# A change to a kernel

A Trainium2 kernel in raw Bass. Each change is traced through the code before it is run; then its result is given, and at the end why.

## The inputs

From the reference program:

~~~python
kernel_name = 'mk_cond_seq_d1_seqx_r8_de44b3'
~~~

The reference program's inputs, by name, type and shape:

~~~text
x: float32 [8, 128, 256]
pos_BxS: int32 [8, 128]
cond_2048: float32 [8, 256]
L0_cond_ln1_w: float32 [256]
L0_cond_ln1_tw: float32 [256, 256]
L0_cond_ln2_w: float32 [256]
L0_cond_ln2_tw: float32 [256, 256]
L0_cond_Wq: float32 [256, 256]
L0_cond_Wk: float32 [32, 256]
L0_cond_Wv: float32 [32, 256]
L0_cond_Wo: float32 [256, 256]
L0_cond_Wg: float32 [1024, 256]
L0_cond_Wu: float32 [1024, 256]
L0_cond_Wd: float32 [256, 1024]
~~~

## The kernel

This version passes the check below. Parts that the changes do not touch are left out, as marked.

~~~python
from contextlib import ExitStack
import numpy as np
import concourse.bass as bass
from concourse import mybir
F32 = mybir.dt.float32
F32R = mybir.dt.float32r
I32 = mybir.dt.int32
ALU = mybir.AluOpType
ACT = mybir.ActivationFunctionType
AX = mybir.AxisListType
P = 128
B, S, D = 8, 128, 256
HEADS, HD = 8, 32
INTER = 1024
EPS = 1e-6
ROPE_BASE = 10000.0
T = B * S
KT = D // P
QKV = HEADS * HD + 2 * HD
NR = HEADS + 1
HALF = HD // 2
PAIRS = B // 2
HT = T // 2
HB = B // 2
IT = INTER // P
WIDE = 512
SCALE = float(np.float32(1.0) / np.sqrt(np.float32(HD)))
TWO_PI = 2.0 * np.pi
def _cut(x, bits):
    e = np.floor(np.log2(x)) - (bits - 1)
    return float(np.floor(x / 2.0 ** e) * 2.0 ** e)
# ... lines 32 to 34 left out
ROUND = 1.5 * 2.0 ** 23
COARSE = 256.0
PI_LOW = float(np.nextafter(np.float32(np.pi), np.float32(0)))
C_COND, C_LN1, C_LN2, C_FREQ = 0, KT * B, KT * B + KT, KT * B + 2 * KT
C_SMALL = C_FREQ + HALF
C_IDENT, C_MASK, C_SEL = 0, P, P + HEADS
C_CONST = C_SEL + 2 * P
CHUNKS = 1 + 3 * (IT // 2)
W_RING = 6
WARM_UPS = (9, 7, 2)
STACK = 3
KD = STACK * HD
QK_RING = 4
TAB_STEPS = 13
POOL_WEIGHTS = (1, 2, 2, 2, 2, 1, 0, 0)
SIN_TABLE = "trig_and_small"
MROWS = 2 * 2 * HEADS
def block_program(nc, smalls, pos, x_t, tw1, tw2, wqkv, weights, consts, out_t):
    with ExitStack() as ctx:
        def sb(name, shape, dt=F32):
            return ctx.enter_context(nc.sbuf_tensor(name, shape, dt))
        def sem(name):
            return ctx.enter_context(nc.semaphore(name))
        small = sb("small", [P, C_SMALL])
        pos_i = sb("pos_i", [P, B], I32)
        const = sb("const", [P, C_CONST])
# ... lines 61 to 66 left out
        w_l = sb("w_l", [P, CHUNKS, WIDE], F32R)
        ones = sb("ones", [P, P])
        eps = sb("eps", [P, 1])
        sel = sb("sel", [MROWS, 2, P], F32R)
        gain1 = sb("gain1", [P, KT, B])
        gain2 = sb("gain2", [P, KT, B])
        norm = sb("norm", [P, KT, HT])
# ... lines 74 to 84 left out
        turned = sb("turned", [P, 2, NR, HD])
        parts = sb("parts", [P, 2, NR, STACK, HD], F32R)
        v = sb("v", [P, B, HD])
        q_t = sb("q_t", [KD, QK_RING, HEADS, S], F32R)
        k_t = sb("k_t", [KD, QK_RING, S], F32R)
        top = sb("top", [P, 2, 2, HEADS])
        top_parts = sb("top_parts", [P, 2, 2, 2, HEADS], F32R)
        top_t = sb("top_t", [MROWS, 2, S])
        top_rows = sb("top_rows", [MROWS, 2, HEADS, S], F32R)
        prob = sb("prob", [P, 2, HEADS, S])
        sum_ln = sb("sum_ln", [P, KT * S])
        sum_inv = sb("sum_inv", [P, 2, KT * S])
# ... lines 97 to 104 left out
        def bank(name):
            return ctx.enter_context(nc.psum_tensor(name, [P, WIDE], F32))
        a_ring = [bank(f"a_ring{i}") for i in range(2)]
        v_ring = [bank(f"v_ring{i}") for i in range(2)]
        s_ring = [bank(f"s_ring{i}") for i in range(2)]
        qkv_bank = bank("qkv_bank")
        pv_bank = bank("pv_bank")
        ld_small, ld_pos, ld_tw1, ld_tw2 = sem("ld_small"), sem("ld_pos"), sem("ld_tw1"), sem("ld_tw2")
        ld_x = [sem(f"ld_x{i}") for i in range(PAIRS)]
        ld_wqkv, ld_const = sem("ld_wqkv"), sem("ld_const")
        ld_w = [sem(f"ld_w{i}") for i in range(W_RING)]
        ones_ready, eps_ready, sel_ready = sem("ones_ready"), sem("eps_ready"), sem("sel_ready")
        scale1_done, scale2_done, gain1_ready, gain2_ready = sem("scale1_done"), sem("scale2_done"), sem("gain1_ready"), sem("gain2_ready")
        tab_step = sem("tab_step")
        trig_ready, table_ready = sem("trig_ready"), sem("table_ready")
        sq_ready, ss_done, ln1_ready, rstd1_ready = sem("sq_ready"), sem("ss_done"), sem("ln1_ready"), sem("rstd1_ready")
        xg_ready, xh_ready, xl_ready = sem("xg_ready"), sem("xh_ready"), sem("xl_ready")
        xl_late_ready = sem("xl_late_ready")
        wqkvh_ready, wqkvl_ready = sem("wqkvh_ready"), sem("wqkvl_ready")
        wh_ready, wl_ready = sem("wh_ready"), sem("wl_ready")
        qkv_done, qkv_read = sem("qkv_done"), sem("qkv_read")
        rope_step = sem("rope_step")
        turned_ready, hi_ready, lo_ready = sem("turned_ready"), sem("hi_ready"), sem("lo_ready")
        a_full, a_free = sem("a_full"), sem("a_free")
        v_full, v_free = sem("v_full"), sem("v_free")
        top_hi, top_ready, rows_ready, top_t_ready = sem("top_hi"), sem("top_ready"), sem("rows_ready"), sem("top_t_ready")
        s_full, s_free = sem("s_full"), sem("s_free")
        pv_done, sumln_ready, suminv_ready, ctxn_ready, ctxh_ready, ctxl_ready = (
            sem("pv_done"), sem("sumln_ready"), sem("suminv_ready"), sem("ctxn_ready"), sem("ctxh_ready"), sem("ctxl_ready"))
        wo1_done, x2_ready = sem("wo1_done"), sem("x2_ready")
        sq2_ready, xg2_ready, rstd2_ready = sem("sq2_ready"), sem("xg2_ready"), sem("rstd2_ready")
        h2_ready, h2h_ready, h2l_ready = sem("h2_ready"), sem("h2h_ready"), sem("h2l_ready")
        acth_ready, actl_ready = sem("acth_ready"), sem("actl_ready")
        down_done = sem("down_done")
        y_ready, stored = sem("y_ready"), sem("stored")
        ident = const[:, C_IDENT:C_IDENT + P]
        def toks(b, n=1):
            return slice(b * S, (b + n) * S)
        def half(h):
            return slice(h * HT, (h + 1) * HT)
        def gate_chunk(i):
            return 1 + 3 * (i // 2)
        def qkv_of(b):
            return {1: s_ring[1], 2: s_ring[0]}.get(b, qkv_bank)
        def pv_of(b):
            return qkv_bank if b == B - 1 else pv_bank
        A_ORDER, V_ORDER = [], []
        for s in range(B):
            A_ORDER += [("k", s), ("q", s, 0)]
            if s % 2 == 0 and s >= 2:
                A_ORDER.append(("top", s // 2 - 1))
            A_ORDER.append(("q", s, 1))
            V_ORDER += [("s1", s, 0), ("s1", s, 1)]
        A_ORDER += [("top", PAIRS - 1), ("ss", 0)]
        V_ORDER += [("wo", 0, 0), ("wo", 0, 1)]
# ... lines 160 to 164 left out
                    A_ORDER.append(("ss", 1))
        A_AT = {k: n for n, k in enumerate(A_ORDER)}
        V_AT = {k: n for n, k in enumerate(V_ORDER)}
        block = ctx.enter_context(nc.Block())
        @block.sync
        def _(sp):
            sp.dma_start(small[:, :], smalls).then_inc(ld_small, 16)
            sp.dma_start(tw1_s[:, :, :], tw1.rearrange("(k p) n -> p k n", p=P)).then_inc(ld_tw1, 16)
            xd = x_t.rearrange("(k p) n -> p k n", p=P)
            for p in range(PAIRS):
                sp.dma_start(x[:, :, toks(2 * p, 2)], xd[:, :, toks(2 * p, 2)]).then_inc(ld_x[p], 16)
                if p == 0:
                    sp.dma_start(wqkv_s[:, :, :], wqkv.rearrange("(k p) n -> p k n", p=P)).then_inc(ld_wqkv, 16)
            sp.dma_start(const[:, :], consts).then_inc(ld_const, 16)
            sp.dma_start(tw2_s[:, :, :], tw2.rearrange("(k p) n -> p k n", p=P)).then_inc(ld_tw2, 16)
            for n in range(CHUNKS):
                if n >= W_RING:
                    sp.wait_ge(wl_ready, n - W_RING + 1)
                sp.dma_start(w_s[:, n % W_RING, :], weights[:, n, :]).then_inc(ld_w[n % W_RING], 16)
            od = out_t.rearrange("(k p) n -> p k n", p=P)
            for h in range(2):
                for m in range(KT):
                    sp.wait_ge(y_ready, KT * h + m + 1)
                    sp.dma_start(od[:, m, half(h)], x[:, m, half(h)]).then_inc(stored, 16)
            sp.wait_ge(stored, 16 * 2 * KT)
        @block.tensor
        def _(pe):
            def a_slot(key):
                n = A_AT[key]
                if n >= 2:
                    pe.wait_ge(a_free, n - 1)
                return a_ring[n % 2]
            def v_slot(key):
                n = V_AT[key]
                if n >= 2:
                    pe.wait_ge(v_free, n - 1)
                return v_ring[n % 2]
            def three_pass(dst, pairs, first=True, last=True):
                terms = [t for wh, wl, xh, xl in pairs for t in ((wh, xh), (wh, xl), (wl, xh))]
                for n, (w, d) in enumerate(terms):
                    mm = pe.matmul(dst, w, d, start=first and n == 0, stop=last and n == len(terms) - 1)
                return mm
            def scales(tw, ld, dst, done):
                pe.wait_ge(ld, 16)
                for m in range(KT):
                    for k in range(KT):
                        mm = pe.matmul(dst[:, m * B:(m + 1) * B], tw[:, k, m * P:(m + 1) * P],
                                       small[:, C_COND + k * B:C_COND + (k + 1) * B], start=k == 0, stop=k == KT - 1)
                mm.then_inc(done, 1)
            def project(b):
                pe.wait_ge(xh_ready, b // 2 + 1)
                if b < 2:
                    pe.wait_ge(xl_ready, 1)
                else:
                    pe.wait_ge(xl_late_ready, b // 2)
                if b >= 3:
                    pe.wait_ge(qkv_read, 1 if b == 3 else b)
                dst = qkv_of(b)[:, 0:QKV]
                terms = [t for k in range(KT) for t in (
                    (norm_h[:, k, toks(b)], wqkv_h[:, k, :]), (norm_l[:, k, toks(b)], wqkv_h[:, k, :]),
                    (norm_h[:, k, toks(b)], wqkv_l[:, k, :]))]
                for n, (w, d) in enumerate(terms):
                    mm = pe.matmul(dst, w, d, start=n == 0, stop=n == len(terms) - 1)
                mm.then_inc(qkv_done, 1)
            def turn_key(b):
                pe.wait_ge(hi_ready, 2 * (b + 1))
                pe.wait_ge(lo_ready, 2 * (b + 1))
                dst = a_slot(("k", b))
                pe.transpose(dst[0:KD, 0:S], parts[:, b % 2, HEADS, :, :].rearrange("p a d -> p (a d)").bitcast(F32),
                             ident).then_inc(a_full, 1)
            def turn_queries(b, g):
                dst = a_slot(("q", b, g))
                for j in range(4):
                    mm = pe.transpose(dst[0:KD, j * S:(j + 1) * S],
                                      parts[:, b % 2, 4 * g + j, :, :].rearrange("p a d -> p (a d)").bitcast(F32), ident)
                mm.then_inc(a_full, 1)
            def scores(b, g):
                pe.wait_ge(a_free, A_AT[("q", b, g)] + 1)
                dst = v_slot(("s1", b, g))
                for j in range(4):
                    mm = pe.matmul(dst[:, j * S:(j + 1) * S], q_t[:, b % QK_RING, 4 * g + j, :], k_t[:, b % QK_RING, :],
                                   start=True, stop=True)
                mm.then_inc(v_full, 1)
            def turn_top(p):
                pe.wait_ge(top_ready, p + 1)
                dst = a_slot(("top", p))
                pe.transpose(dst[0:MROWS, 0:S],
                             top_parts[:, p % 2, :, :, :].rearrange("p a b h -> p (a b h)").bitcast(F32),
                             ident).then_inc(a_full, 1)
            def scores_t(b, g):
                pe.wait_ge(rows_ready, b // 2 * 2 + g + 1)
                n = 2 * b + g
                if n >= 2:
                    pe.wait_ge(s_free, n - 1)
                elif n == 0:
                    pe.wait_ge(qkv_read, 3)
                dst = s_ring[n % 2][:, :]
                heads = slice(4 * g, 4 * g + 4)
                pe.matmul(dst, k_t[:, b % QK_RING, :], q_t[:, b % QK_RING, heads, :].rearrange("p h t -> p (h t)"),
                          start=True, stop=False)
                pe.matmul(dst, sel[:, b % 2, :], top_rows[:, b // 2 % 2, heads, :].rearrange("p h t -> p (h t)"),
                          start=False, stop=True).then_inc(s_full, 1)
            def values(b):
                pe.wait_ge(s_free, 2 * b + 2)
                if b == B - 1:
                    pe.wait_ge(qkv_read, B)
                elif b >= 1:
                    pe.wait_ge(ctxn_ready, b)
                for n, w in enumerate((v[:, b, :], ones[:, 0:HD])):
                    for t in range(KT):
                        for j in range(4):
                            at = n * KT * S + t * S
                            mm = pe.matmul(pv_of(b)[HD * j:HD * (j + 1), at:at + S], w, prob[:, b % 2, 4 * t + j, :],
                                           start=True, stop=True, tile_position=(0, HD * j))
                mm.then_inc(pv_done, 1)
            def out_project(h, m):
                pe.wait_ge(wl_ready, 1)
                pe.wait_ge(ctxh_ready, HB * (h + 1))
                pe.wait_ge(ctxl_ready, HB * (h + 1))
                dst = pv_of(B - 2 + m) if h else v_slot(("wo", h, m))
                cols = [slice(k * D + m * P, k * D + (m + 1) * P) for k in range(KT)]
                three_pass(dst[:, :], [(w_h[:, 0, cols[k]], w_l[:, 0, cols[k]], ctx_h[:, k, half(h)], ctx_l[:, k, half(h)])
                                       for k in range(KT)]).then_inc(wo1_done if h else v_full, 1)
            def sum_squares(h):
                dst = a_slot(("ss", h))
                for k in range(KT):
                    pe.wait_ge(sq2_ready, KT * h + k + 1)
                    mm = pe.matmul(dst[:, :], ones[:, :], square[:, k, :], start=k == 0, stop=k == KT - 1)
                mm.then_inc(a_full, 1)
# ... lines 294 to 303 left out
            def down(h, i):
# ... lines 305 to 310 left out
                if i == 0 and h == 1:
                    pe.wait_ge(y_ready, KT)
                for m in range(KT):
                    r = slice(i % 2 * D + m * P, i % 2 * D + (m + 1) * P)
                    mm = three_pass(s_ring[m][:, :], [(w_h[:, chunk, r], w_l[:, chunk, r], act_h[:, n % 3, :], act_l[:, n % 3, :])],
                                    first=i == 0, last=i == IT - 1)
                mm.then_inc(down_done, 1)
            def warm_up(n):
                for _ in range(n):
                    pe.matmul(s_ring[0][:, 0:P], ones[:, :], ones[:, :], start=True, stop=True)
            def first_squares(p):
                pe.wait_ge(sq_ready, p + 1)
                for b in range(2):
                    for k in range(KT):
                        mm = pe.matmul(pv_bank[:, 2 * p + b:2 * p + b + 1], square[:, k, toks(2 * (p % 2) + b)], ones[:, 0:1],
                                       start=k == 0, stop=k == KT - 1)
                mm.then_inc(ss_done, 1)
            pe.wait_ge(ones_ready, 1)
            warm_up(WARM_UPS[0])
            pe.wait_ge(ld_small, 16)
            scales(tw1_s, ld_tw1, v_ring[0], scale1_done)
            warm_up(WARM_UPS[1])
            pe.wait_ge(wqkvh_ready, 1)
            pe.wait_ge(wqkvl_ready, 1)
            project(0)
            first_squares(0)
            project(1)
            scales(tw2_s, ld_tw2, v_ring[1], scale2_done)
            first_squares(1)
            warm_up(WARM_UPS[2])
            pe.wait_ge(ld_const, 16)
            for s in range(B):
                turn_key(s)
                turn_queries(s, 0)
                if s == 3:
                    pe.wait_ge(sel_ready, 1)
                if s >= 3:
                    scores_t(s - 3, 0)
                if s % 2 == 0 and s >= 2:
                    turn_top(s // 2 - 1)
                turn_queries(s, 1)
                if s >= 3:
                    scores_t(s - 3, 1)
                if s == 0:
                    project(2)
                    first_squares(2)
                    pe.wait_ge(gain1_ready, KT)
                    pe.wait_ge(gain2_ready, KT)
                if s == 2:
# ... lines 360 to 362 left out
                    project(s + 2)
                if s == 3:
                    pe.wait_ge(ln1_ready, PAIRS)
                if s >= 3:
                    values(s - 3)
                scores(s, 1)
            out_project(0, 0)
            turn_top(PAIRS - 1)
            scores_t(B - 3, 0)
# ... lines 372 to 396 left out
        def _(act_e):
            act_e.dma_start(pos_i[:, :], pos).then_inc(ld_pos, 16)
            def copy(dst, src):
                return nc.scalar.activation(dst, src, ACT.Copy)
            def cut_x(p):
                act_e.wait_ge(xg_ready, p + 1)
                copy(norm_h[:, :, toks(2 * p, 2)], norm[:, :, toks(2 * (p % 2), 2)]).then_inc(xh_ready, 1)
            def square_x(p):
                act_e.wait_ge(ld_x[p], 16)
                if p >= 2:
                    act_e.wait_ge(ss_done, p - 1)
                nc.scalar.activation(square[:, :, toks(2 * (p % 2), 2)], x[:, :, toks(2 * p, 2)], ACT.Square).then_inc(sq_ready, 1)
            def cut_weight(n):
                act_e.wait_ge(ld_w[n % W_RING], 16 * (n // W_RING + 1))
                copy(w_h[:, n, :], w_s[:, n % W_RING, :]).then_inc(wh_ready, 1)
            def take(key):
                n = A_AT[key]
                act_e.wait_ge(a_full, n + 1)
                return a_ring[n % 2]
            def take_key(b):
                if b >= QK_RING:
                    act_e.wait_ge(s_full, 2 * (b - QK_RING) + 2)
                src = take(("k", b))
                copy(k_t[:, b % QK_RING, :], src[0:KD, 0:S]).then_inc(a_free, 1)
            def take_queries(b, g):
                src = take(("q", b, g))
                copy(q_t[:, b % QK_RING, 4 * g:4 * g + 4, :],
                     src[0:KD, :].rearrange("p (h t) -> p h t", h=4)).then_inc(a_free, 1)
            def take_top(p):
                src = take(("top", p))
                if p >= 2:
                    act_e.wait_ge(rows_ready, 2 * (p - 1))
                nc.scalar.activation(top_t[:, p % 2, :], src[0:MROWS, 0:S], ACT.Copy).then_inc(a_free, 1)
            def exps(b, g):
                if b >= 2 and g == 0:
                    act_e.wait_ge(pv_done, b - 1)
                n = 2 * b + g
                act_e.wait_ge(s_full, n + 1)
                nc.scalar.activation(prob[:, b % 2, 4 * g:4 * g + 4, :], s_ring[n % 2][:, :].rearrange("p (h t) -> p h t", h=4),
                                     ACT.Exp, scale=SCALE).then_inc(s_free, 1)
            def invert_sums(b):
                act_e.wait_ge(pv_done, b + 1)
                if b >= 1:
                    act_e.wait_ge(suminv_ready, b)
                nc.scalar.activation(sum_ln[:, :], pv_of(b)[:, KT * S:2 * KT * S], ACT.Ln).then_inc(sumln_ready, 1)
                act_e.wait_ge(sumln_ready, b + 1)
                if b >= 2:
                    act_e.wait_ge(ctxn_ready, b - 1)
                nc.scalar.activation(sum_inv[:, b % 2, :], sum_ln[:, :], ACT.Exp, scale=-1.0).then_inc(suminv_ready, 1)
            def cut_ctx(b):
                act_e.wait_ge(ctxn_ready, b + 1)
                copy(ctx_h[:, :, toks(b)], ctx_n[:, b % 2, :, :]).then_inc(ctxh_ready, 1)
            def square_x2(h, m):
                if h:
                    act_e.wait_ge(a_full, A_AT[("ss", 0)] + 1)
                    act_e.wait_ge(x2_ready, m + 1)
                else:
                    act_e.wait_ge(ss_done, PAIRS)
                    act_e.wait_ge(v_free, V_AT[("wo", 0, m)] + 1)
                nc.scalar.activation(square[:, m, :], x[:, m, half(h)], ACT.Square).then_inc(sq2_ready, 1)
            def root2(h):
                src = take(("ss", h))
                if h:
                    act_e.wait_ge(h2_ready, KT * h)
                nc.scalar.activation(rstd2[:, :], src[:, :], ACT.Ln, scale=1.0 / D, bias=eps[:, 0:1]).then_inc(a_free, 1)
                act_e.wait_ge(a_free, A_AT[("ss", h)] + 1)
                nc.scalar.activation(rstd2[:, :], rstd2[:, :], ACT.Exp, scale=-0.5).then_inc(rstd2_ready, 1)
            def cut_h2(h):
                for k in range(KT):
                    act_e.wait_ge(h2_ready, KT * h + k + 1)
                    copy(norm_h[:, k, half(h)], norm[:, k, :]).then_inc(h2h_ready, 1)
            def silu(h, i):
                n = h * IT + i
                src = take(("g", h, i))
                if n >= 2:
                    act_e.wait_ge(v_free, V_AT[("u",) + divmod(n - 2, IT)] + 1)
                nc.scalar.activation(gate[:, n % 2, :], src[:, :], ACT.Silu).then_inc(a_free, 1)
            def root1(p):
                act_e.wait_ge(ss_done, p + 1)
                r = slice(2 * p, 2 * p + 2)
                nc.scalar.activation(rms_ln[:, r], pv_bank[:, r], ACT.Ln, scale=1.0 / D, bias=eps[:, 0:1]).then_inc(ln1_ready, 1)
                act_e.wait_ge(ln1_ready, p + 1)
                nc.scalar.activation(rstd1[:, r], rms_ln[:, r], ACT.Exp, scale=-0.5).then_inc(rstd1_ready, 1)
            def cut_weights(n):
                for i in range(n):
                    if chunk[0] < CHUNKS:
                        cut_weight(chunk[0])
                        chunk[0] += 1
# ... lines 485 to 501 left out
            for s in range(B):
                if s >= 4:
                    invert_sums(s - 4)
                take_key(s)
                take_queries(s, 0)
                if s % 2 == 0 and s >= 2:
                    take_top(s // 2 - 1)
                if s >= 3:
                    exps(s - 3, 0)
                take_queries(s, 1)
                if s >= 3:
                    exps(s - 3, 1)
                if s >= 4:
                    cut_ctx(s - 4)
# ... lines 516 to 518 left out
                if s == 1:
                    square_x(3)
                    cut_x(3)
                    act_e.wait_ge(ld_const, 16)
                    copy(sel[:, :, :], const[0:MROWS, C_SEL:C_SEL + 2 * P].rearrange("p (b n) -> p b n", b=2)).then_inc(sel_ready, 1)
                if s == 2:
                    root1(3)
                cut_weights(2 if s else 1)
# ... lines 527 to 556 left out
        def _(dve):
            ve = nc.vector
            table = [0]
            def tab(ins):
                table[0] += 1
                ins.then_inc(tab_step, 1)
                dve.wait_ge(tab_step, table[0])
            def count_turns(count_scale):
                tab(ve.tensor_scalar(turns[:, :, :], angle[:, :, :], count_scale, ROUND, ALU.mult, ALU.add))
                tab(ve.tensor_scalar(turns[:, :, :], turns[:, :, :], -ROUND, None, ALU.add))
            def take_turns(unit):
                for part in (PI_1, PI_2, PI_3):
                    tab(ve.scalar_tensor_tensor(out=angle[:, :, :], in0=turns[:, :, :], scalar=-part * unit,
                                                in1=angle[:, :, :], op0=ALU.mult, op1=ALU.add))
            def gain(scale, c_ln, dst, done, ready):
                dve.wait_ge(done, 1)
                for k in range(KT):
                    ve.tensor_scalar(dst[:, k, :], scale[:, k * B:(k + 1) * B], 1.0, small[:, c_ln + k:c_ln + k + 1],
                                     ALU.add, ALU.mult).then_inc(ready, 1)
            def gain_x(p):
                r = toks(2 * p, 2)
                dve.wait_ge(ld_x[p], 16)
                dve.wait_ge(gain1_ready, KT)
                if p >= 2:
                    dve.wait_ge(xh_ready, p - 1)
                    (dve.wait_ge(xl_ready, 1) if p == 2 else dve.wait_ge(xl_late_ready, 1))
                ve.tensor_tensor(norm[:, :, toks(2 * (p % 2), 2)].rearrange("p k (b t) -> p k b t", b=2),
                                 x[:, :, r].rearrange("p k (b t) -> p k b t", b=2),
                                 gain1[:, :, 2 * p:2 * p + 2].unsqueeze(3).to_broadcast([P, KT, 2, S]),
                                 ALU.mult).then_inc(xg_ready, 1)
            def rest_x(p):
                r = toks(2 * p, 2)
                dve.wait_ge(xh_ready, p + 1)
                ve.tensor_tensor(norm_l[:, :, r], norm[:, :, toks(2 * (p % 2), 2)], norm_h[:, :, r].bitcast(F32), ALU.subtract).then_inc(xl_ready, 1)
            def rotate(b):
                s = b % 2
                dve.wait_ge(qkv_done, b + 1)
                if b >= 2:
                    dve.wait_ge(a_full, A_AT[("q", b - 2, 1)] + 1)
                bank_b = qkv_of(b)
                src = bank_b[:, 0:NR * HD].rearrange("p (h a d) -> p h a d", h=NR, a=2)
                if b == 0:
                    dve.wait_ge(trig_ready, 2)
                ve.tensor_tensor(by_cos[:, :, :].rearrange("p h (a d) -> p h a d", a=2), src,
                                 trig[:, 1, b, :].unsqueeze(1).unsqueeze(1).to_broadcast([P, NR, 2, HALF]),
                                 ALU.mult).then_inc(rope_step, 1)
                dve.wait_ge(rstd1_ready, b // 2 + 1)
                for a, sine in ((0, 2), (1, 0)):
                    ve.scalar_tensor_tensor(out=by_sin[:, :, :].rearrange("p h (a d) -> p h a d", a=2)[:, :, a, :], in0=src[:, :, 1 - a, :],
                                            scalar=rstd1[:, b:b + 1], in1=trig[:, sine, b, :].unsqueeze(1).to_broadcast([P, NR, HALF]),
                                            op0=ALU.mult, op1=ALU.mult).then_inc(rope_step, 1)
                ve.tensor_scalar(v[:, b, :], bank_b[:, NR * HD:QKV], rstd1[:, b:b + 1], None, ALU.mult).then_inc(qkv_read, 1)
                dve.wait_ge(rope_step, 3 * (b + 1))
                ve.scalar_tensor_tensor(out=turned[:, s, :, :], in0=by_cos[:, :, :], scalar=rstd1[:, b:b + 1], in1=by_sin[:, :, :],
                                        op0=ALU.mult, op1=ALU.add).then_inc(turned_ready, 1)
                dve.wait_ge(turned_ready, b + 1)
                ve.tensor_copy(parts[:, s, HEADS, 0:2, :],
                               turned[:, s, HEADS, :].unsqueeze(1).to_broadcast([P, 2, HD])).then_inc(hi_ready, 1)
                ve.tensor_copy(parts[:, s, 0:HEADS, 0:STACK:2, :],
                               turned[:, s, 0:HEADS, :].unsqueeze(2).to_broadcast([P, HEADS, 2, HD])).then_inc(hi_ready, 1)
                for n, (heads, lo) in enumerate(((slice(HEADS, NR), 2), (slice(0, HEADS), 1))):
                    dve.wait_ge(hi_ready, 2 * b + n + 1)
                    ve.tensor_tensor(parts[:, s, heads, lo, :], turned[:, s, heads, :],
                                     parts[:, s, heads, 0, :].bitcast(F32), ALU.subtract).then_inc(lo_ready, 1)
            def maxima(b, g):
                n = V_AT[("s1", b, g)]
                dve.wait_ge(v_full, n + 1)
                if g == 0 and b >= 4:
                    dve.wait_ge(top_ready, b // 2 - 1)
                ve.tensor_reduce(top[:, b // 2 % 2, b % 2, 4 * g:4 * g + 4],
                                 v_ring[n % 2][:, :].rearrange("p (h k) -> p h k", h=4), AX.X, ALU.max).then_inc(v_free, 1)
            def cut_top(p):
                dve.wait_ge(v_free, V_AT[("s1", 2 * p + 1, 1)] + 1)
                if p >= 2:
                    dve.wait_ge(a_full, A_AT[("top", p - 2)] + 1)
                ve.tensor_copy(top_parts[:, p % 2, 0, :, :], top[:, p % 2, :, :]).then_inc(top_hi, 1)
                dve.wait_ge(top_hi, p + 1)
                ve.tensor_tensor(top_parts[:, p % 2, 1, :, :], top[:, p % 2, :, :],
                                 top_parts[:, p % 2, 0, :, :].bitcast(F32), ALU.subtract).then_inc(top_ready, 1)
            def norm_ctx(b):
                dve.wait_ge(suminv_ready, b + 1)
                if b >= 2:
                    dve.wait_ge(ctxh_ready, b - 1)
                    dve.wait_ge(ctxl_ready, b - 1)
                ve.tensor_tensor(ctx_n[:, b % 2, :, :].rearrange("p k t -> p (k t)"), pv_of(b)[:, 0:KT * S],
                                 sum_inv[:, b % 2, :], ALU.mult).then_inc(ctxn_ready, 1)
            def residual1(h, m):
                if h:
                    dve.wait_ge(wo1_done, m + 1)
                    src, done = pv_of(B - 2 + m), x2_ready
                else:
                    n = V_AT[("wo", 0, m)]
                    dve.wait_ge(v_full, n + 1)
                    src, done = v_ring[n % 2], v_free
                ve.tensor_tensor(x[:, m, half(h)], src[:, :], x[:, m, half(h)], ALU.add).then_inc(done, 1)
            def scale_h2(h):
                dve.wait_ge(rstd2_ready, h + 1)
                for k in range(KT):
                    dve.wait_ge(xg2_ready, KT * h + k + 1)
                    ve.tensor_tensor(norm[:, k, :], norm[:, k, :], rstd2[:, :], ALU.mult).then_inc(h2_ready, 1)
            def rest_h2(h):
                for k in range(KT):
                    dve.wait_ge(h2h_ready, KT * h + k + 1)
                    ve.tensor_tensor(norm_l[:, k, half(h)], norm[:, k, :], norm_h[:, k, half(h)].bitcast(F32),
                                     ALU.subtract).then_inc(h2l_ready, 1)
# ... lines 662 to 672 left out
                ve.tensor_tensor(act_l[:, n % 3, :], act[:, n % 2, :], act_h[:, n % 3, :].bitcast(F32),
                                 ALU.subtract).then_inc(actl_ready, 1)
            def residual2(h):
                dve.wait_ge(down_done, IT * (h + 1))
                for m in range(KT):
                    ve.tensor_tensor(x[:, m, half(h)], s_ring[m][:, :], x[:, m, half(h)], ALU.add).then_inc(y_ready, 1)
            ve.memset(eps[:, :], EPS).then_inc(eps_ready, 1)
            dve.wait_ge(ld_pos, 16)
            dve.wait_ge(ld_small, 16)
# ... lines 682 to 698 left out
            gain_x(1)
            rotate(0)
            gain(v_ring[1], C_LN2, gain2, scale2_done, gain2_ready)
            gain_x(2)
            for s in range(B):
                if s >= 4:
                    norm_ctx(s - 4)
                if s + 1 < B:
                    rotate(s + 1)
                maxima(s, 0)
                maxima(s, 1)
                if s == 0:
                    gain_x(3)
                if s % 2:
                    cut_top(s // 2)
            norm_ctx(B - 4)
# ... lines 715 to 732 left out
        def _(pool):
            gp = nc.gpsimd
            gp.memset(ones[:, :], 1.0).then_inc(ones_ready, 1)
            def rest_weight(n):
                pool.wait_ge(wh_ready, n + 1)
                gp.tensor_tensor(w_l[:, n, :], w_s[:, n % W_RING, :], w_h[:, n, :].bitcast(F32), ALU.subtract).then_inc(wl_ready, 1)
            def rest_x(p):
                r = toks(2 * p, 2)
                pool.wait_ge(xh_ready, p + 1)
                gp.tensor_tensor(norm_l[:, :, r], norm[:, :, toks(2 * (p % 2), 2)], norm_h[:, :, r].bitcast(F32), ALU.subtract).then_inc(xl_late_ready, 1)
            def spread_top(p):
                pool.wait_ge(a_free, A_AT[("top", p)] + 1)
                if p >= 2:
                    pool.wait_ge(s_full, 4 * (p - 1))
                for g in range(2):
                    heads = slice(4 * g, 4 * g + 4)
                    gp.tensor_tensor(top_rows[:, p % 2, heads, :], top_t[:, p % 2, :].unsqueeze(1).to_broadcast([MROWS, 4, S]),
                                     const[0:MROWS, C_MASK + 4 * g:C_MASK + 4 * g + 4].unsqueeze(2).to_broadcast([MROWS, 4, S]),
                                     ALU.mult).then_inc(rows_ready, 1)
            def rest_ctx(b):
                pool.wait_ge(ctxh_ready, b + 1)
                gp.tensor_tensor(ctx_l[:, :, toks(b)], ctx_n[:, b % 2, :, :], ctx_h[:, :, toks(b)].bitcast(F32),
                                 ALU.subtract).then_inc(ctxl_ready, 1)
            def gain_x2(h):
                if h:
                    pool.wait_ge(h2l_ready, KT)
                for k in range(KT):
                    if h:
                        pool.wait_ge(x2_ready, k + 1)
                    else:
                        pool.wait_ge(v_free, V_AT[("wo", 0, k)] + 1)
                    gp.tensor_tensor(norm[:, k, :].rearrange("p (b t) -> p b t", b=HB), x[:, k, half(h)].rearrange("p (b t) -> p b t", b=HB),
                                     gain2[:, k, HB * h:HB * (h + 1)].unsqueeze(2).to_broadcast([P, HB, S]),
                                     ALU.mult).then_inc(xg2_ready, 1)
            pool.wait_ge(wqkvh_ready, 1)
            gp.tensor_tensor(wqkv_l[:, :, :], wqkv_s[:, :, :], wqkv_h[:, :, :].bitcast(F32), ALU.subtract).then_inc(wqkvl_ready, 1)
            rest_x(1)
            rest_weight(0)
            chunk = 1
            for s in range(B):
                if s < 2:
                    rest_x(s + 2)
                if s == 2:
                    pool.wait_ge(ld_const, 16)
                if s % 2 == 0 and s >= 2:
                    spread_top(s // 2 - 1)
                if s >= 4:
                    rest_ctx(s - 4)
                for _ in range(POOL_WEIGHTS[s]):
                    rest_weight(chunk)
                    chunk += 1
            spread_top(PAIRS - 1)
            pool.wait_ge(gain2_ready, KT)
            gain_x2(0)
            for b in range(B - 4, B):
                rest_ctx(b)
            for n in range(chunk, CHUNKS):
                rest_weight(n)
            gain_x2(1)
def kernel(x, pos_BxS, cond_2048, L0_cond_ln1_w, L0_cond_ln1_tw, L0_cond_ln2_w, L0_cond_ln2_tw,
# ... lines 793 to 796 left out
    def rows(a):
        a = np.asarray(a)
        return a.reshape(KT, P, -1).transpose(1, 0, 2).reshape(P, -1)
    def turned(a):
        return np.ascontiguousarray(np.asarray(a).T)
    freq = (np.float32(1.0) / np.float32(ROPE_BASE) ** (np.arange(0, HD, 2, dtype=np.float32) / np.float32(HD))).astype(np.float32)
    const = np.zeros((P, C_CONST), np.float32)
    const[:, C_IDENT:C_IDENT + P] = np.eye(P, dtype=np.float32)
    for r in range(MROWS):
        const[r, C_MASK + r % HEADS] = -1.0
        b = r // HEADS % 2
        const[r, C_SEL + b * P:C_SEL + (b + 1) * P] = 1.0
    w_gate, w_up, w_down = rows(turned(L0_cond_Wg)), rows(turned(L0_cond_Wu)), np.asarray(L0_cond_Wd).T
    chunks = [rows(turned(L0_cond_Wo))]
    for c in range(IT // 2):
# ... lines 812 to 827 left out
    for name, a in arrays.items():
        a = np.ascontiguousarray(a)
        feeds[f"in_{name}"] = a
        args.append(nc.dram_tensor(f"in_{name}", a.shape, _mybir.dt.from_np(a.dtype), kind="ExternalInput").ap())
    out = nc.dram_tensor("out_t", (D, T), _mybir.dt.float32, kind="ExternalOutput").ap()
# ... lines 833 to 836 left out
~~~

## The check

Each version is built for the chip and then run in the instruction-level simulator with its race detector on. The run must end, and the outputs must be finite and agree with the reference within bounds. A version can fail by a data race, a semaphore race, a deadlock, NaN or inf, wrong values, a read of memory that it has not written, or a refusal by the build. The simulator fills memory that was never written with NaN and refuses most reads of bytes that still belong to an earlier tile.

## Change 1, to the kernel above

~~~diff
--- before.py
+++ after.py
@@ -41,14 +41,15 @@
 C_CONST = C_SEL + 2 * P
 CHUNKS = 1 + 3 * (IT // 2)
 W_RING = 6
-WARM_UPS = (9, 7, 2)
+WARM_UPS = (9, 3, 2)
 STACK = 3
 KD = STACK * HD
 QK_RING = 4
 TAB_STEPS = 13
-POOL_WEIGHTS = (1, 2, 2, 2, 2, 1, 0, 0)
+POOL_WEIGHTS = (1, 2, 1, 1, 1, 1, 0, 0)
 SIN_TABLE = "trig_and_small"
 MROWS = 2 * 2 * HEADS
+assert KD + MROWS == P
 def block_program(nc, smalls, pos, x_t, tw1, tw2, wqkv, weights, consts, out_t):
     with ExitStack() as ctx:
         def sb(name, shape, dt=F32):
@@ -67,7 +68,6 @@
         w_l = sb("w_l", [P, CHUNKS, WIDE], F32R)
         ones = sb("ones", [P, P])
         eps = sb("eps", [P, 1])
-        sel = sb("sel", [MROWS, 2, P], F32R)
         gain1 = sb("gain1", [P, KT, B])
         gain2 = sb("gain2", [P, KT, B])
         norm = sb("norm", [P, KT, HT])
@@ -85,12 +85,11 @@
         turned = sb("turned", [P, 2, NR, HD])
         parts = sb("parts", [P, 2, NR, STACK, HD], F32R)
         v = sb("v", [P, B, HD])
-        q_t = sb("q_t", [KD, QK_RING, HEADS, S], F32R)
-        k_t = sb("k_t", [KD, QK_RING, S], F32R)
+        q_t = sb("q_t", [P, QK_RING, HEADS, S], F32R)
+        k_t = sb("k_t", [P, QK_RING, S], F32R)
         top = sb("top", [P, 2, 2, HEADS])
         top_parts = sb("top_parts", [P, 2, 2, 2, HEADS], F32R)
-        top_t = sb("top_t", [MROWS, 2, S])
-        top_rows = sb("top_rows", [MROWS, 2, HEADS, S], F32R)
+        top_t = sb("top_t", [P, 2, S])
         prob = sb("prob", [P, 2, HEADS, S])
         sum_ln = sb("sum_ln", [P, KT * S])
         sum_inv = sb("sum_inv", [P, 2, KT * S])
@@ -119,7 +118,7 @@
         trig_ready, table_ready = sem("trig_ready"), sem("table_ready")
         sq_ready, ss_done, ln1_ready, rstd1_ready = sem("sq_ready"), sem("ss_done"), sem("ln1_ready"), sem("rstd1_ready")
         xg_ready, xh_ready, xl_ready = sem("xg_ready"), sem("xh_ready"), sem("xl_ready")
-        xl_late_ready = sem("xl_late_ready")
+        xg_late_ready, xl_late_ready = sem("xg_late_ready"), sem("xl_late_ready")
         wqkvh_ready, wqkvl_ready = sem("wqkvh_ready"), sem("wqkvl_ready")
         wh_ready, wl_ready = sem("wh_ready"), sem("wl_ready")
         qkv_done, qkv_read = sem("qkv_done"), sem("qkv_read")
@@ -136,6 +135,7 @@
         h2_ready, h2h_ready, h2l_ready = sem("h2_ready"), sem("h2h_ready"), sem("h2l_ready")
         acth_ready, actl_ready = sem("acth_ready"), sem("actl_ready")
         down_done = sem("down_done")
+        down0_done = sem("down0_done")
         y_ready, stored = sem("y_ready"), sem("stored")
         ident = const[:, C_IDENT:C_IDENT + P]
         def toks(b, n=1):
@@ -147,13 +147,12 @@
         def qkv_of(b):
             return {1: s_ring[1], 2: s_ring[0]}.get(b, qkv_bank)
         def pv_of(b):
-            return qkv_bank if b == B - 1 else pv_bank
+            return qkv_bank if b >= B - 3 and b % 2 else pv_bank
         A_ORDER, V_ORDER = [], []
         for s in range(B):
-            A_ORDER += [("k", s), ("q", s, 0)]
+            A_ORDER += [("k", s), ("q", s, 0), ("q", s, 1)]
             if s % 2 == 0 and s >= 2:
                 A_ORDER.append(("top", s // 2 - 1))
-            A_ORDER.append(("q", s, 1))
             V_ORDER += [("s1", s, 0), ("s1", s, 1)]
         A_ORDER += [("top", PAIRS - 1), ("ss", 0)]
         V_ORDER += [("wo", 0, 0), ("wo", 0, 1)]
@@ -165,6 +164,7 @@
                     A_ORDER.append(("ss", 1))
         A_AT = {k: n for n, k in enumerate(A_ORDER)}
         V_AT = {k: n for n, k in enumerate(V_ORDER)}
+        y_parts = [(0, half(0)), (1, half(0)), (0, half(1)), (1, toks(HB, 2)), (1, toks(HB + 2, 2))]
         block = ctx.enter_context(nc.Block())
         @block.sync
         def _(sp):
@@ -182,11 +182,10 @@
                     sp.wait_ge(wl_ready, n - W_RING + 1)
                 sp.dma_start(w_s[:, n % W_RING, :], weights[:, n, :]).then_inc(ld_w[n % W_RING], 16)
             od = out_t.rearrange("(k p) n -> p k n", p=P)
-            for h in range(2):
-                for m in range(KT):
-                    sp.wait_ge(y_ready, KT * h + m + 1)
-                    sp.dma_start(od[:, m, half(h)], x[:, m, half(h)]).then_inc(stored, 16)
-            sp.wait_ge(stored, 16 * 2 * KT)
+            for n, (m, cols) in enumerate(y_parts):
+                sp.wait_ge(y_ready, n + 1)
+                sp.dma_start(od[:, m, cols], x[:, m, cols]).then_inc(stored, 16)
+            sp.wait_ge(stored, 16 * len(y_parts))
         @block.tensor
         def _(pe):
             def a_slot(key):
@@ -242,17 +241,16 @@
                 pe.wait_ge(a_free, A_AT[("q", b, g)] + 1)
                 dst = v_slot(("s1", b, g))
                 for j in range(4):
-                    mm = pe.matmul(dst[:, j * S:(j + 1) * S], q_t[:, b % QK_RING, 4 * g + j, :], k_t[:, b % QK_RING, :],
+                    mm = pe.matmul(dst[:, j * S:(j + 1) * S], q_t[0:KD, b % QK_RING, 4 * g + j, :], k_t[0:KD, b % QK_RING, :],
                                    start=True, stop=True)
                 mm.then_inc(v_full, 1)
             def turn_top(p):
                 pe.wait_ge(top_ready, p + 1)
                 dst = a_slot(("top", p))
-                pe.transpose(dst[0:MROWS, 0:S],
-                             top_parts[:, p % 2, :, :, :].rearrange("p a b h -> p (a b h)").bitcast(F32),
-                             ident).then_inc(a_full, 1)
+                pe.matmul(dst[KD:P, 0:S], top_parts[:, p % 2, :, :, :].rearrange("p a b h -> p (a b h)").bitcast(F32),
+                          ident, start=True, stop=True, tile_position=(0, KD)).then_inc(a_full, 1)
             def scores_t(b, g):
-                pe.wait_ge(rows_ready, b // 2 * 2 + g + 1)
+                pe.wait_ge(rows_ready, 2 * b + g + 1)
                 n = 2 * b + g
                 if n >= 2:
                     pe.wait_ge(s_free, n - 1)
@@ -261,15 +259,13 @@
                 dst = s_ring[n % 2][:, :]
                 heads = slice(4 * g, 4 * g + 4)
                 pe.matmul(dst, k_t[:, b % QK_RING, :], q_t[:, b % QK_RING, heads, :].rearrange("p h t -> p (h t)"),
-                          start=True, stop=False)
-                pe.matmul(dst, sel[:, b % 2, :], top_rows[:, b // 2 % 2, heads, :].rearrange("p h t -> p (h t)"),
-                          start=False, stop=True).then_inc(s_full, 1)
+                          start=True, stop=True).then_inc(s_full, 1)
             def values(b):
                 pe.wait_ge(s_free, 2 * b + 2)
-                if b == B - 1:
+                if b == B - 3:
                     pe.wait_ge(qkv_read, B)
                 elif b >= 1:
-                    pe.wait_ge(ctxn_ready, b)
+                    pe.wait_ge(ctxn_ready, b if b < B - 3 else b - 1)
                 for n, w in enumerate((v[:, b, :], ones[:, 0:HD])):
                     for t in range(KT):
                         for j in range(4):
@@ -314,6 +310,8 @@
                     r = slice(i % 2 * D + m * P, i % 2 * D + (m + 1) * P)
                     mm = three_pass(s_ring[m][:, :], [(w_h[:, chunk, r], w_l[:, chunk, r], act_h[:, n % 3, :], act_l[:, n % 3, :])],
                                     first=i == 0, last=i == IT - 1)
+                    if m == 0 and i == IT - 1:
+                        mm.then_inc(down0_done, 1)
                 mm.then_inc(down_done, 1)
             def warm_up(n):
                 for _ in range(n):
@@ -329,11 +327,11 @@
             warm_up(WARM_UPS[0])
             pe.wait_ge(ld_small, 16)
             scales(tw1_s, ld_tw1, v_ring[0], scale1_done)
+            first_squares(0)
             warm_up(WARM_UPS[1])
             pe.wait_ge(wqkvh_ready, 1)
             pe.wait_ge(wqkvl_ready, 1)
             project(0)
-            first_squares(0)
             project(1)
             scales(tw2_s, ld_tw2, v_ring[1], scale2_done)
             first_squares(1)
@@ -343,14 +341,14 @@
                 turn_key(s)
                 turn_queries(s, 0)
                 if s == 3:
-                    pe.wait_ge(sel_ready, 1)
+                    pe.wait_ge(sel_ready, QK_RING // 2)
                 if s >= 3:
                     scores_t(s - 3, 0)
-                if s % 2 == 0 and s >= 2:
-                    turn_top(s // 2 - 1)
                 turn_queries(s, 1)
                 if s >= 3:
                     scores_t(s - 3, 1)
+                if s % 2 == 0 and s >= 2:
+                    turn_top(s // 2 - 1)
                 if s == 0:
                     project(2)
                     first_squares(2)
@@ -363,9 +361,12 @@
                     project(s + 2)
                 if s == 3:
                     pe.wait_ge(ln1_ready, PAIRS)
+                if s >= B - 2:
+                    scores(s, 1)
                 if s >= 3:
                     values(s - 3)
-                scores(s, 1)
+                if s < B - 2:
+                    scores(s, 1)
             out_project(0, 0)
             turn_top(PAIRS - 1)
             scores_t(B - 3, 0)
@@ -399,7 +400,10 @@
             def copy(dst, src):
                 return nc.scalar.activation(dst, src, ACT.Copy)
             def cut_x(p):
-                act_e.wait_ge(xg_ready, p + 1)
+                if p < 2:
+                    act_e.wait_ge(xg_ready, p + 1)
+                else:
+                    act_e.wait_ge(xg_late_ready, p - 1)
                 copy(norm_h[:, :, toks(2 * p, 2)], norm[:, :, toks(2 * (p % 2), 2)]).then_inc(xh_ready, 1)
             def square_x(p):
                 act_e.wait_ge(ld_x[p], 16)
@@ -417,16 +421,16 @@
                 if b >= QK_RING:
                     act_e.wait_ge(s_full, 2 * (b - QK_RING) + 2)
                 src = take(("k", b))
-                copy(k_t[:, b % QK_RING, :], src[0:KD, 0:S]).then_inc(a_free, 1)
+                copy(k_t[0:KD, b % QK_RING, :], src[0:KD, 0:S]).then_inc(a_free, 1)
             def take_queries(b, g):
                 src = take(("q", b, g))
-                copy(q_t[:, b % QK_RING, 4 * g:4 * g + 4, :],
+                copy(q_t[0:KD, b % QK_RING, 4 * g:4 * g + 4, :],
                      src[0:KD, :].rearrange("p (h t) -> p h t", h=4)).then_inc(a_free, 1)
             def take_top(p):
                 src = take(("top", p))
                 if p >= 2:
-                    act_e.wait_ge(rows_ready, 2 * (p - 1))
-                nc.scalar.activation(top_t[:, p % 2, :], src[0:MROWS, 0:S], ACT.Copy).then_inc(a_free, 1)
+                    act_e.wait_ge(rows_ready, 4 * (p - 1))
+                copy(top_t[KD:P, p % 2, :], src[KD:P, 0:S]).then_inc(a_free, 1)
             def exps(b, g):
                 if b >= 2 and g == 0:
                     act_e.wait_ge(pv_done, b - 1)
@@ -504,11 +508,11 @@
                     invert_sums(s - 4)
                 take_key(s)
                 take_queries(s, 0)
-                if s % 2 == 0 and s >= 2:
-                    take_top(s // 2 - 1)
                 if s >= 3:
                     exps(s - 3, 0)
                 take_queries(s, 1)
+                if s % 2 == 0 and s >= 2:
+                    take_top(s // 2 - 1)
                 if s >= 3:
                     exps(s - 3, 1)
                 if s >= 4:
@@ -520,7 +524,8 @@
                     square_x(3)
                     cut_x(3)
                     act_e.wait_ge(ld_const, 16)
-                    copy(sel[:, :, :], const[0:MROWS, C_SEL:C_SEL + 2 * P].rearrange("p (b n) -> p b n", b=2)).then_inc(sel_ready, 1)
+                    for r in range(0, QK_RING, 2):
+                        copy(k_t[KD:P, r:r + 2, :], const[KD:P, C_SEL:C_SEL + 2 * P].rearrange("p (b n) -> p b n", b=2)).then_inc(sel_ready, 1)
                 if s == 2:
                     root1(3)
                 cut_weights(2 if s else 1)
@@ -577,9 +582,6 @@
                 r = toks(2 * p, 2)
                 dve.wait_ge(ld_x[p], 16)
                 dve.wait_ge(gain1_ready, KT)
-                if p >= 2:
-                    dve.wait_ge(xh_ready, p - 1)
-                    (dve.wait_ge(xl_ready, 1) if p == 2 else dve.wait_ge(xl_late_ready, 1))
                 ve.tensor_tensor(norm[:, :, toks(2 * (p % 2), 2)].rearrange("p k (b t) -> p k b t", b=2),
                                  x[:, :, r].rearrange("p k (b t) -> p k b t", b=2),
                                  gain1[:, :, 2 * p:2 * p + 2].unsqueeze(3).to_broadcast([P, KT, 2, S]),
@@ -673,9 +675,13 @@
                 ve.tensor_tensor(act_l[:, n % 3, :], act[:, n % 2, :], act_h[:, n % 3, :].bitcast(F32),
                                  ALU.subtract).then_inc(actl_ready, 1)
             def residual2(h):
-                dve.wait_ge(down_done, IT * (h + 1))
-                for m in range(KT):
-                    ve.tensor_tensor(x[:, m, half(h)], s_ring[m][:, :], x[:, m, half(h)], ALU.add).then_inc(y_ready, 1)
+                for m, cols in y_parts[:KT] if h == 0 else y_parts[KT:]:
+                    if m == 0:
+                        dve.wait_ge(down0_done, h + 1)
+                    else:
+                        dve.wait_ge(down_done, IT * (h + 1))
+                    ve.tensor_tensor(x[:, m, cols], s_ring[m][:, cols.start - h * HT:cols.stop - h * HT], x[:, m, cols],
+                                     ALU.add).then_inc(y_ready, 1)
             ve.memset(eps[:, :], EPS).then_inc(eps_ready, 1)
             dve.wait_ge(ld_pos, 16)
             dve.wait_ge(ld_small, 16)
@@ -699,7 +705,6 @@
             gain_x(1)
             rotate(0)
             gain(v_ring[1], C_LN2, gain2, scale2_done, gain2_ready)
-            gain_x(2)
             for s in range(B):
                 if s >= 4:
                     norm_ctx(s - 4)
@@ -707,8 +712,6 @@
                     rotate(s + 1)
                 maxima(s, 0)
                 maxima(s, 1)
-                if s == 0:
-                    gain_x(3)
                 if s % 2:
                     cut_top(s // 2)
             norm_ctx(B - 4)
@@ -736,19 +739,35 @@
             def rest_weight(n):
                 pool.wait_ge(wh_ready, n + 1)
                 gp.tensor_tensor(w_l[:, n, :], w_s[:, n % W_RING, :], w_h[:, n, :].bitcast(F32), ALU.subtract).then_inc(wl_ready, 1)
+            def gain_x(p):
+                r = toks(2 * p, 2)
+                pool.wait_ge(ld_x[p], 16)
+                pool.wait_ge(gain1_ready, KT)
+                pool.wait_ge(xh_ready, p - 1)
+                if p == 2:
+                    pool.wait_ge(xl_ready, 1)
+                else:
+                    pool.wait_ge(xl_late_ready, 1)
+                gp.tensor_tensor(norm[:, :, toks(2 * (p % 2), 2)].rearrange("p k (b t) -> p k b t", b=2),
+                                 x[:, :, r].rearrange("p k (b t) -> p k b t", b=2),
+                                 gain1[:, :, 2 * p:2 * p + 2].unsqueeze(3).to_broadcast([P, KT, 2, S]),
+                                 ALU.mult).then_inc(xg_late_ready, 1)
             def rest_x(p):
                 r = toks(2 * p, 2)
                 pool.wait_ge(xh_ready, p + 1)
                 gp.tensor_tensor(norm_l[:, :, r], norm[:, :, toks(2 * (p % 2), 2)], norm_h[:, :, r].bitcast(F32), ALU.subtract).then_inc(xl_late_ready, 1)
-            def spread_top(p):
+            def spread_top(b, last):
+                p = b // 2
+                pool.wait_ge(*last)
                 pool.wait_ge(a_free, A_AT[("top", p)] + 1)
-                if p >= 2:
-                    pool.wait_ge(s_full, 4 * (p - 1))
+                if b >= QK_RING:
+                    pool.wait_ge(s_full, 2 * (b - QK_RING) + 2)
                 for g in range(2):
                     heads = slice(4 * g, 4 * g + 4)
-                    gp.tensor_tensor(top_rows[:, p % 2, heads, :], top_t[:, p % 2, :].unsqueeze(1).to_broadcast([MROWS, 4, S]),
-                                     const[0:MROWS, C_MASK + 4 * g:C_MASK + 4 * g + 4].unsqueeze(2).to_broadcast([MROWS, 4, S]),
+                    gp.tensor_tensor(q_t[KD:P, b % QK_RING, heads, :], top_t[KD:P, p % 2, :].unsqueeze(1).to_broadcast([MROWS, 4, S]),
+                                     const[KD:P, C_MASK + 4 * g:C_MASK + 4 * g + 4].unsqueeze(2).to_broadcast([MROWS, 4, S]),
                                      ALU.mult).then_inc(rows_ready, 1)
+                pool.wait_ge(rows_ready, 2 * b + 2)
             def rest_ctx(b):
                 pool.wait_ge(ctxh_ready, b + 1)
                 gp.tensor_tensor(ctx_l[:, :, toks(b)], ctx_n[:, b % 2, :, :], ctx_h[:, :, toks(b)].bitcast(F32),
@@ -766,7 +785,9 @@
                                      ALU.mult).then_inc(xg2_ready, 1)
             pool.wait_ge(wqkvh_ready, 1)
             gp.tensor_tensor(wqkv_l[:, :, :], wqkv_s[:, :, :], wqkv_h[:, :, :].bitcast(F32), ALU.subtract).then_inc(wqkvl_ready, 1)
+            gain_x(2)
             rest_x(1)
+            gain_x(3)
             rest_weight(0)
             chunk = 1
             for s in range(B):
@@ -774,16 +795,19 @@
                     rest_x(s + 2)
                 if s == 2:
                     pool.wait_ge(ld_const, 16)
-                if s % 2 == 0 and s >= 2:
-                    spread_top(s // 2 - 1)
+                if s >= 2:
+                    spread_top(s - 2, last)
                 if s >= 4:
                     rest_ctx(s - 4)
+                    last = (ctxl_ready, s - 3)
                 for _ in range(POOL_WEIGHTS[s]):
                     rest_weight(chunk)
                     chunk += 1
-            spread_top(PAIRS - 1)
+                    last = (wl_ready, chunk)
+            spread_top(B - 2, last)
             pool.wait_ge(gain2_ready, KT)
             gain_x2(0)
+            spread_top(B - 1, (xg2_ready, KT))
             for b in range(B - 4, B):
                 rest_ctx(b)
             for n in range(chunk, CHUNKS):
@@ -803,9 +827,9 @@
     const = np.zeros((P, C_CONST), np.float32)
     const[:, C_IDENT:C_IDENT + P] = np.eye(P, dtype=np.float32)
     for r in range(MROWS):
-        const[r, C_MASK + r % HEADS] = -1.0
+        const[KD + r, C_MASK + r % HEADS] = -1.0
         b = r // HEADS % 2
-        const[r, C_SEL + b * P:C_SEL + (b + 1) * P] = 1.0
+        const[KD + r, C_SEL + b * P:C_SEL + (b + 1) * P] = 1.0
     w_gate, w_up, w_down = rows(turned(L0_cond_Wg)), rows(turned(L0_cond_Wu)), np.asarray(L0_cond_Wd).T
     chunks = [rows(turned(L0_cond_Wo))]
     for c in range(IT // 2):
~~~

### Trace

1. Hunks in order.
- Constants: `WARM_UPS`, `POOL_WEIGHTS` shrink; `KD + MROWS == P` (96 + 32).
- `sel`, `top_rows` removed; `q_t`, `k_t`, `top_t` grow to 128 partitions.
- New semaphores `xg_late_ready`, `down0_done`.
- `pv_of`: `qkv_bank` for b = 5, 7.
- `A_ORDER`: top after ("q", s, 1). `y_parts`: five stores.
- PE: `scores` reads `0:KD`; `turn_top` becomes a matmul into partitions 96:128; `scores_t` is one matmul, `rows_ready` 2b+g+1; `values` waits; `down` adds `down0_done`; `first_squares(0)`, `turn_top`, `scores(s, 1)` move; `sel_ready` 2.
- ACT: `cut_x`, `take_key`, `take_queries`, `take_top`; selector copied into `k_t[KD:P]`.
- DVE: `gain_x(2)`, `gain_x(3)` leave; `residual2` split.
- Pool: `gain_x`, per-batch `spread_top` into `q_t[KD:P]`, new order.
- Host: mask and selector rows shifted by `KD`.

2. Operands of `turn_top`. The stationary operand is [128, 32], the output starts at PSUM partition 96, and `tile_position=(0, KD)` matches it, as the Trainium skill page "TensorE: Matmul & The Clock Gate" requires. Pool reads `top_t[KD:P]` and `const[KD:P]`, both in SBUF with one start partition. Legal.

3. Values of the merged matmul. Row r of `k_t[KD:P, slot]` is 1 where `r // HEADS % 2` equals slot % 2; slot = b % 4, so parity is b % 2. `q_t[KD + r, slot, h]` holds `top_t` times −1 where r % 8 = h. The contraction subtracts high plus low maximum. The two copies raise `sel_ready` to 2 before `scores_t(0, 0)`.

4. Counts of `rows_ready`. `spread_top(b)` adds 2, so `scores_t(b, g)` at 2b+g+1 names its own instruction: (0,0) 1, (3,1) 8, (7,1) 16. The overwrite of `q_t[KD:P, b % 4]` waits `s_full` 2(b−4)+2, covering `scores_t(b-4, 1)`. `take_top(2)` waits 4, `take_top(3)` waits 8: both readers of that `top_t` slot are done.

5. The a-ring in the loop. s = 0: k0 0, q00 1, q01 2; s = 1: 3–5; s = 2: 6–8, top0 9. PE issues `turn_key`, `turn_queries(s,0)`, `turn_queries(s,1)`, `turn_top`; ACT takes in the same order. The ring agrees.

6. Start-up with `gain_x` on Pool. `gain_x(2)` needs `xh_ready` 1 and `xl_ready` 1; `rest_x(1)` needs `xh_ready` 2; `gain_x(3)` needs `xl_late_ready` 1. A cycle needs ACT's `cut_x(2)` to wait on `xg_late_ready` 1 before `cut_x(1)`, which contradicts the counts of `xh_ready`. Pool's s = 0 trip: `rest_x(2)`, `rest_weight(1)`; s = 1: `rest_x(3)` needs `cut_x(3)` in ACT's s = 1, whose `xg_late_ready` 2 comes earlier. ACT's prelude is left out.

7. Weight ring. Pool finishes chunks 0–1 by s = 0, 3 by s = 1, 4, 5, 6, 7 by s = 2..5, and the rest only after `spread_top(7)`. ACT cuts one chunk at s = 0 and two per later trip, so chunk 12 falls at s = 6, or at s = 5 or earlier with two or more prelude cuts. The load of chunk n waits `wl_ready` n−5. Chunk 12 needs 7, that is `rest_weight(6)` in Pool's s = 4, after `spread_top(2)` (top1, taken in ACT's s = 4 before its cuts) and `rest_ctx(0)` (`cut_ctx(0)`, same trip, earlier). Without prelude cuts: ACT s = 4 cuts 7, 8 (`wl_ready` 3); s = 5 cuts 9, 10 (5, Pool s = 2); s = 6 cuts 11, 12. No cycle, and up to four prelude cuts still close. `wl_ready` 8 from s = 5 exceeds every need.

8. Pool tail against PE tail. Pool: `spread_top(6)`, `gain_x2(0)`, `spread_top(7)`. `spread_top(6)` needs top3 taken and `s_full` 6. PE after the loop: `out_project(0, 0)`, `turn_top(3)`, `scores_t(5, 0)`. `out_project(0, 0)` needs `ctxl_ready` 4, `rest_ctx(3)` in Pool's s = 7, after `spread_top(5)` (top2, `s_full` 4): met. `gain_x2(0)` needs `v_free` for wo(0,0) and wo(0,1), so `scores_t(7, 0)` (`rows_ready` 15) must follow `out_project(0, 1)`. The earlier Pool order had `spread_top(3)` ahead of `gain_x2(0)`; the new dependency is decided in PE lines 372–396, which are left out. `rest_ctx(4..7)` follow and depend on no later Pool step.

9. Banks in `values`. b = 4, s = 7: `pv_bank`, `ctxn_ready` 4. b = 5: `qkv_bank`, waits `qkv_read` 8 only. That counter comes from the `v` scaling in `rotate(7)`, issued after the three other reads of the bank; the VectorE queue is strict FIFO per the Trainium skill page "PSUM — Partial Sum Buffer". b = 6: `pv_bank`, `ctxn_ready` 5, covering `norm_ctx(4)` and, through `suminv_ready` and `sumln_ready`, the Ln read. b = 7: `qkv_bank`, `ctxn_ready` 6 covers batch 5. `pv_of(6)` and `pv_of(7)` in `out_project(1, m)` are unchanged. `prob` reuse rests on `pv_done` b−1, unchanged.

10. Move of `first_squares(0)`. It waits `sq_ready` 1 and writes `pv_bank` columns 0:2. `root1(0)` reads after `ss_done` 1, while `first_squares(1)` later writes columns 2:4 of the same bank. Is that read ordered before the write? `first_squares(1)` waits `sq_ready` 2 only, plus `project(1)`'s waits on `xh_ready` 1, `xl_ready` 1. The distance grows with the move; ACT's order of `root1(0)` and `square_x(1)` is left out.

11. `scores(s, 1)` before `values` for s = 6, 7. It needs `a_free` for q(s,1) and a `v_free` from `maxima(s-1, 1)`; neither depends on `values(s-3)`. `V_ORDER` is untouched.

12. The increment in `down`. At i = 7, m = 0, `mm.then_inc(down0_done, 1)` attaches to the m = 0 matmul; the final `mm.then_inc(down_done, 1)` attaches to the m = 1 matmul. No instruction carries two. `residual2` reads `s_ring[0]` after `down0_done` h+1 while PE writes `s_ring[1]`, a different bank. `y_ready` counts 1, 2 for h = 0, so `down(1, 0)`'s wait on `KT` holds; 3–5 for h = 1, columns 0:512, 0:256, 256:512. SP waits n+1 and ends on `stored` 80. DVE's wait on `down_done` stays ahead of the m = 1 add.

13. Neighbours on Pool. `spread_top` first waits `last`, the previous Pool completion: at s = 2 `(wl_ready, 4)`, chunks 0–3 done; s = 6 `(wl_ready, 8)`; s = 7 `(ctxl_ready, 3)`; tail `(ctxl_ready, 4)`. All are reachable. It ends on `rows_ready` 2b+2, its own count. ACT's writes to `q_t[0:KD]` and Pool's to `q_t[KD:P]` are disjoint partitions. `norm` reuse in `gain_x(2)` is closed by `xh_ready` 1 and `xl_ready` 1.

14. Space. Widening `q_t` and `k_t` adds no bytes per partition; `sel` and `top_rows` free 9 KiB.

15. Forecast. No printed line gives a certain fault. The riskiest new access is Pool's write into `q_t[KD:P]`, closed by `pool.wait_ge(s_full, 2 * (b - QK_RING) + 2)` and `rows_ready`. The open risks are a tail deadlock in step 8 and a bank race in step 10, both on unseen lines. A pass is the likelier outcome.

Verdict before the run: it passes the check (chance of passing: 62 in 100).

### Result

The version passed the check.

## Why change 1 passed

A near version failed with a data race:

~~~text
RaceCondition: Serialization hazard (Pool instruction with Q7 core 6 reading SBUF partitions 96-111 then Pool instruction with Q7 core 0 reading SBUF partitions 96-111): the earlier instruction is Pool instruction #16 and engine Pool is only synchronized with Pool instructions through #10 when the current instruction issues; two Q7 cores both reading, or both writing, the same 16 SBUF partitions at the same time can corrupt data and hang the Pool engine (seen on trn2 hardware). Make the Pool engine wait for the earlier instruction's completion before it issues the current one.
Earlier instruction:
[cut]
~~~

From that version to this one:

~~~diff
--- before.py
+++ after.py
@@ -757,6 +757,7 @@
                 pool.wait_ge(xh_ready, p + 1)
                 gp.tensor_tensor(norm_l[:, :, r], norm[:, :, toks(2 * (p % 2), 2)], norm_h[:, :, r].bitcast(F32), ALU.subtract).then_inc(xl_late_ready, 1)
-            def spread_top(b):
+            def spread_top(b, last):
                 p = b // 2
+                pool.wait_ge(*last)
                 pool.wait_ge(a_free, A_AT[("top", p)] + 1)
                 if b >= QK_RING:
@@ -767,4 +768,5 @@
                                      const[KD:P, C_MASK + 4 * g:C_MASK + 4 * g + 4].unsqueeze(2).to_broadcast([MROWS, 4, S]),
                                      ALU.mult).then_inc(rows_ready, 1)
+                pool.wait_ge(rows_ready, 2 * b + 2)
             def rest_ctx(b):
                 pool.wait_ge(ctxh_ready, b + 1)
@@ -795,14 +797,16 @@
                     pool.wait_ge(ld_const, 16)
                 if s >= 2:
-                    spread_top(s - 2)
+                    spread_top(s - 2, last)
                 if s >= 4:
                     rest_ctx(s - 4)
+                    last = (ctxl_ready, s - 3)
                 for _ in range(POOL_WEIGHTS[s]):
                     rest_weight(chunk)
                     chunk += 1
-            spread_top(B - 2)
+                    last = (wl_ready, chunk)
+            spread_top(B - 2, last)
             pool.wait_ge(gain2_ready, KT)
             gain_x2(0)
-            spread_top(B - 1)
+            spread_top(B - 1, (xg2_ready, KT))
             for b in range(B - 4, B):
                 rest_ctx(b)
~~~

The weak place is `spread_top`. Its operands moved to `KD:P`, which starts at partition 96. Q7 cores are counted from the operand's start partition, so core 0 now serves 96–111. The full-width neighbours (`rest_weight`, `rest_ctx`, `gain_x2`) serve those partitions with core 6. In the earlier kernel `spread_top` used `0:MROWS`, which has the same core map as its neighbours, and that protected it.

The deciding rule comes from the message: two Q7 cores both reading, or both writing, the same 16 partitions at once can corrupt data and hang Pool. The Trainium skill page "GPSIMD Engine Reference" adds that consecutive Pool instructions are no barrier between cores.

The near version had only the `a_free` and `s_full` waits, neither of which is a Pool completion. Its pair, core 6 then core 0, is likely `rest_weight(3)` followed by `spread_top(0)`. `pool.wait_ge(*last)` closes that direction:
- `wl_ready` 4, 5, 6, 7, 8 for s = 2..6
- `ctxl_ready` 3 at s = 7 and 4 for `spread_top(6)`
- `xg2_ready` 2 for `spread_top(7)`

`pool.wait_ge(rows_ready, 2 * b + 2)` closes the reverse order, core 0 then core 6. No run of a version without that line alone is shown.

On a chip. No chip run of this version is shown, and a pass in the simulator leaves that open.

The trace in hindsight. The reasons only partly reach the cause. Step 13 listed the deciding waits with correct values but tested only that they are reachable. Neither it nor step 2 noticed that start partition 96 changes the core map. Step 15 therefore named the `s_full` wait and `rows_ready` as what closes the write into `q_t[KD:P]`, not `pool.wait_ge(*last)`; the failing near version has the `s_full` wait and the `rows_ready` wait of `scores_t` too.

Step 6 is false in "`cut_x(2)` to wait on `xg_late_ready` 1 before `cut_x(1)`". Besides `ld_x[2]` 16 and `gain1_ready` 2, `gain_x(2)` needs only `xh_ready` 1 (`cut_x(0)`) and `xl_ready` 1, so that order makes no cycle.

Steps 6, 7, 8 and 10 rested on left-out lines. The run settles the tail deadlock of step 8 and the bank race of step 10 for the simulator only.

To carry over. When a change gives a Pool compute instruction operands that start at a partition other than its neighbours' start, work out which Q7 core serves each 16 partitions.
